# A change to a kernel

A Trainium2 kernel in Tile for eight cores. Each change is traced through the code before it is run; then its result is given, and at the end why.

## The inputs

From the reference program:

~~~python
kernel_name = 'mk_seq_postln_d1_jaxref_r4_da0119'
~~~

The reference program's inputs, by name, type and shape, before any split over the cores:

~~~text
L0_attn_x: bfloat16 [8, 512, 256]
L0_attn_sf_w: bfloat16 [256, 256]
L0_attn_sf_b: bfloat16 [256]
L0_attn_mask: bfloat16 [256, 256]
L0_attn_wq: bfloat16 [256, 256]
L0_attn_bq: bfloat16 [256]
L0_attn_wk: bfloat16 [256, 256]
L0_attn_bk: bfloat16 [256]
L0_attn_wv: bfloat16 [256, 256]
L0_attn_bv: bfloat16 [256]
L0_attn_wo: bfloat16 [256, 256]
L0_attn_bo: bfloat16 [256]
L0_attn_ff1_w: bfloat16 [1024, 256]
L0_attn_ff1_b: bfloat16 [1024]
L0_attn_ff2_w: bfloat16 [256, 1024]
L0_attn_ff2_b: bfloat16 [256]
L0_attn_g1: bfloat16 [256]
L0_attn_b1: bfloat16 [256]
L0_attn_g2: bfloat16 [256]
L0_attn_b2: bfloat16 [256]
L0_attn_g3: bfloat16 [256]
L0_attn_b3: bfloat16 [256]
L0_ffn_centroids: bfloat16 [8, 256]
L0_ffn_ln_g: bfloat16 [8, 256]
L0_ffn_ln_b: bfloat16 [8, 256]
L0_ffn_w1: bfloat16 [8, 1024, 256]
L0_ffn_b1: bfloat16 [8, 1024]
L0_ffn_w2: bfloat16 [8, 256, 1024]
L0_ffn_b2: bfloat16 [8, 256]
~~~

## The kernel

This version passes the check below.

~~~python
import numpy as np
import concourse.bass as bass
from concourse import mybir
from concourse.libnrt import PhysicalAddress, get_dma_mask_from_physical, logical_to_physical_core_id
F32 = mybir.dt.float32
BF = mybir.dt.bfloat16
F16 = mybir.dt.float16
ALU = mybir.AluOpType
ACTF = mybir.ActivationFunctionType
AX = mybir.AxisListType
ALL = ("core_a", "core_b", "hbm")
GROUPS = [list(range(8))]
CAP = 128
SP = 256
def input_shard_spec():
    return {
        "L0_attn_x": (ALL, None, None),
        "L0_attn_ff1_w": (ALL, None),
        "L0_attn_ff2_w": (None, ALL),
        "L0_ffn_w1": (ALL, None, None),
        "L0_ffn_w2": (ALL, None, None),
        "L0_ffn_ln_g": (ALL, None),
        "L0_ffn_ln_b": (ALL, None),
        "L0_ffn_b1": (ALL, None),
    }
def kernel(tc, ins, outs):
    nc = tc.nc
    I = {k.replace("L0_attn_", "").replace("L0_ffn_", "e_"): v[:] for k, v in ins.items()}
    out = outs[0]
    with (
        tc.sbuf_pool(name="keep", bufs=1) as kp,
        tc.sbuf_pool(name="work", bufs=2) as wk,
        tc.psum_pool(name="ps", bufs=1) as ps,
        tc.manual_schedule(engines={mybir.EngineType.PE, mybir.EngineType.DVE, mybir.EngineType.Activation}),
    ):
        ring = [list(range(8)), 0]
        def set_ring(ids):
            ring[0], ring[1] = ids, 0
        def bank(shape, dt, name):
            b = ring[0][ring[1] % len(ring[0])]
            ring[1] += 1
            return ps.tile(shape, dt, name=name, tag="b%d" % b)
        xb = kp.tile([128, 4, 256], BF, name="xb")
        xsrc = I["x"][0].rearrange("(t p) f -> p t f", p=128)
        def load_nat(name, eng):
            t = kp.tile([128, 2, 256], BF, name="n_" + name)
            eng.dma_start(out=t[:], in_=I[name].rearrange("(o p) i -> p o i", p=128))
            return t
        def load_vecs(tile_, names, eng):
            r0 = 0
            for n in names:
                src = I[n]
                src = src.rearrange("(r f) -> r f", f=128) if len(src.shape) == 1 else src.rearrange("e (r f) -> (e r) f", f=128)
                k = src.shape[0]
                eng.dma_start(out=tile_[r0:r0 + k, :], in_=src)
                r0 += k
        ident = kp.tile([128, 128], BF, name="ident")
        nc.gpsimd.memset(ident[:], 0.0)
        nc.gpsimd.affine_select(out=ident[:], in_=ident[:], pattern=[[-1, 128]], compare_op=ALU.not_equal,
                                fill=1.0, base=0, channel_multiplier=1)
        vr0 = kp.tile([4, 128], BF, name="vr0")
        load_vecs(vr0, ["g1", "b1"], nc.scalar)
        nc.sync.dma_start(out=xb[:, 0:2], in_=xsrc[:, 0:2])
        nc.sync.dma_start(out=xb[:, 2:4], in_=xsrc[:, 2:4])
        tc.keep_in_program_order(nc.scalar.preload_act_table(ACTF.Sqrt))
        sfw_n = load_nat("sf_w", nc.sync)
        msk_n = load_nat("mask", nc.sync)
        rowb = kp.tile([1, 4, 256], BF, name="rowb")
        nc.sync.dma_start(out=rowb[:, 0, :], in_=I["sf_b"].unsqueeze(0))
        wq_n = load_nat("wq", nc.sync)
        wk_n = load_nat("wk", nc.sync)
        wv_n = load_nat("wv", nc.sync)
        eps_t = kp.tile([128, 1], F32, name="eps_t")
        nc.gpsimd.memset(eps_t[:], 1e-5)
        ones1 = kp.tile([1, 128], BF, name="ones1")
        nc.gpsimd.memset(ones1[:], 1.0)
        vrA = kp.tile([8, 128], BF, name="vrA")
        load_vecs(vrA, ["g2", "b2", "bq", "bk"], nc.gpsimd)
        ARR = np.zeros((128, 16), np.float32)
        p = np.arange(128)
        ARR[:, 0] = ((p // 16) % 2 == 0)
        ARR[:, 1] = ((p // 16) % 2 == 1)
        for e in range(8):
            ARR[:, 2 + e] = e * SP + p
        cst_d = nc.inline_tensor(ARR)
        cst = kp.tile([128, 16], F32, name="cst")
        nc.gpsimd.dma_start(out=cst[:], in_=cst_d[:])
        vrB = kp.tile([24, 128], BF, name="vrB")
        load_vecs(vrB, ["e_ln_g", "e_ln_b", "e_b1", "g3", "b3", "ff1_b"], nc.gpsimd)
        w1_n = kp.tile([128, 8, 256], BF, name="w1_n", tag="A")
        nc.sync.dma_start(out=w1_n[:], in_=I["e_w1"][0].rearrange("(c p) d -> p c d", p=128))
        w2_n = kp.tile([128, 2, 1024], BF, name="w2_n", tag="B")
        nc.sync.dma_start(out=w2_n[:], in_=I["e_w2"][0].rearrange("(o p) f -> p o f", p=128))
        ff1_n = kp.tile([128, 256], BF, name="ff1_n")
        nc.sync.dma_start(out=ff1_n[:], in_=I["ff1_w"])
        ff2_n = kp.tile([128, 2, 128], BF, name="ff2_n")
        nc.sync.dma_start(out=ff2_n[:], in_=I["ff2_w"].rearrange("(o p) i -> p o i", p=128))
        nc.sync.dma_start(out=rowb[:, 1, :], in_=I["bv"].unsqueeze(0))
        wo_n = load_nat("wo", nc.sync)
        bo_bc = kp.tile([128, 256], BF, name="bo_bc")
        nc.sync.dma_start(out=bo_bc[:], in_=I["bo"].unsqueeze(0).broadcast_to([128, 256]))
        nc.sync.dma_start(out=rowb[:, 3, :], in_=I["ff2_b"].unsqueeze(0))
        cen_n = kp.tile([8, 256], BF, name="cen_n")
        nc.sync.dma_start(out=cen_n[:], in_=I["e_centroids"])
        eb2 = kp.tile([8, 256], BF, name="eb2")
        nc.sync.dma_start(out=eb2[:], in_=I["e_b2"])
        caus = kp.tile([128, 128], BF, name="caus")
        nc.gpsimd.memset(caus[:], 1.0)
        nc.gpsimd.affine_select(out=caus[:], in_=caus[:], pattern=[[1, 128]], compare_op=ALU.is_ge,
                                fill=0.0, base=0, channel_multiplier=-1)
        va = kp.tile([128, 4, 16, 32], BF, name="va")
        nc.gpsimd.memset(va[:, :, :, 17:32], 0.0)
        nc.gpsimd.memset(va[:, :, :, 16:17], 1.0)
        act_copy, dve_copy = nc.scalar.copy, nc.vector.tensor_copy
        def warm(n):
            if n:
                junk = bank([128, 4, 128], F32, "junk")
                for _ in range(n):
                    nc.tensor.matmul(junk[:], lhsT=ident[:], rhs=ident[:].unsqueeze(1).broadcast_to([128, 4, 128]),
                                     start=True, stop=True)
        def ln_stats(src_of, name):
            mv = wk.tile([128, 2, 2], F32, name="mv_" + name, bufs=2)
            sts = []
            for i in range(2):
                st = wk.tile([128, 6], F32, name="st", bufs=4)
                nc.vector.bn_stats(out=st[:], in_=src_of(i))
                sts.append(st)
            for i in range(2):
                nc.vector.bn_aggr(out=mv[:, i, :], in_=sts[i][:])
            return mv
        def ln_sd(mv, name):
            sd = wk.tile([128, 2], F32, name="sd_" + name, bufs=2)
            nc.scalar.activation(out=sd[:], in_=mv[:, :, 1], func=ACTF.Sqrt, bias=eps_t[:], scale=1.0)
            return sd
        def ln_apply(src_of, mv, sd, name):
            rs = wk.tile([128, 2], F32, name="rs_" + name, bufs=2)
            nc.vector.reciprocal(out=rs[:], in_=sd[:])
            xhs = []
            for i in range(2):
                xh = wk.tile([128, 256], BF, name="xh", bufs=4)
                nc.vector.tensor_scalar(out=xh[:], in0=src_of(i), scalar1=mv[:, i, 0:1], scalar2=rs[:, i:i + 1],
                                        op0=ALU.subtract, op1=ALU.mult)
                xhs.append(xh)
            return xhs
        def pair_T(xhs, dst, h, g, b, dve=True):
            trs = [bank([128, 256], BF, "tr") for _ in range(2)]
            for k in range(2):
                for i in range(2):
                    nc.tensor.transpose(out=trs[k][:, i * 128:(i + 1) * 128], in_=xhs[i][:, k * 128:(k + 1) * 128],
                                        identity=ident[:])
            def evac():
                for k in range(2):
                    d = dst[:, k, h * 256:(h + 1) * 256]
                    if k and dve:
                        nc.vector.tensor_scalar(out=d, in0=trs[k][:], scalar1=g(k), scalar2=b(k), op0=ALU.mult, op1=ALU.add)
                    else:
                        nc.scalar.activation(out=d, in_=trs[k][:], func=ACTF.Identity, scale=g(k), bias=b(k))
            return evac
        def weight_T(nat):
            tr = bank([128, 2, 256], BF, "trw")
            for k in range(2):
                for o in range(2):
                    nc.tensor.transpose(out=tr[:, k, o * 128:(o + 1) * 128], in_=nat[:, o, k * 128:(k + 1) * 128],
                                        identity=ident[:])
            return tr
        def weight_out(tr, name, copy):
            wt = kp.tile([128, 2, 256], BF, name="t_" + name)
            copy(out=wt[:], in_=tr[:])
            return wt
        def vec_T(rows, n):
            tr = bank([128, n], BF, "trv")
            nc.tensor.transpose(out=tr[:], in_=rows[:], identity=ident[0:n, 0:n])
            return tr
        def vec_out(tr, n, name):
            c = kp.tile([128, n], F32, name=name)
            nc.vector.tensor_copy(out=c[:], in_=tr[:])
            return c
        def bias_bank(brow, name):
            acc = bank([128, 2, 256], F32, name)
            nc.tensor.matmul(acc[:], lhsT=ones1[:], rhs=rowb[:, brow:brow + 1, :].broadcast_to([1, 2, 256]),
                             start=True, stop=True)
            return acc
        def add_mm(dst, lhsT, rhs):
            nc.tensor.matmul(dst, lhsT=lhsT, rhs=rhs, start=False, stop=True, skip_group_check=True)
        x1 = kp.tile([128, 4, 256], F32, name="x1", tag="G")
        lnT = kp.tile([128, 2, 512], BF, name="ln1T", tag="lnT_a")
        xp = lambda h: (lambda i: xb[:, 2 * h + i])
        x1p = lambda h: (lambda i: x1[:, 2 * h + i])
        warm(5)
        mv0 = ln_stats(xp(0), "a0")
        mv1 = ln_stats(xp(1), "a1")
        sd0, sd1 = ln_sd(mv0, "a0"), ln_sd(mv1, "a1")
        xh0 = ln_apply(xp(0), mv0, sd0, "a0")
        trv0 = vec_T(vr0, 4)
        g1c, b1c = (lambda k: c0[:, k:k + 1]), (lambda k: c0[:, 2 + k:3 + k])
        ev0 = pair_T(xh0, lnT, 0, g1c, b1c, dve=False)
        c0 = vec_out(trv0, 4, "c0")
        W_n = kp.tile([128, 2, 256], BF, name="W_n")
        nc.vector.tensor_tensor(out=W_n[:], in0=sfw_n[:], in1=msk_n[:], op=ALU.mult)
        xh1 = ln_apply(xp(1), mv1, sd1, "a1")
        trs = weight_T(W_n)
        sfT = weight_out(trs, "sf", dve_copy)
        ev1 = pair_T(xh1, lnT, 1, g1c, b1c)
        ev0()
        ev1()
        accs1 = [bias_bank(0, "acc") for _ in range(2)]
        s2 = []
        trq = weight_T(wq_n)
        for h in range(2):
            for i in range(2):
                t = 2 * h + i
                for k in range(2):
                    add_mm(accs1[h][:, i, :], lnT[:, k, t * 128:(t + 1) * 128], sfT[:, k, :])
        trk = weight_T(wk_n)
        trA = vec_T(vrA, 8)
        def x1_add(h):
            nc.vector.tensor_tensor(out=x1[:, 2 * h:2 * h + 2], in0=accs1[h][:], in1=xb[:, 2 * h:2 * h + 2], op=ALU.add)
        x1_add(0)
        mv0 = ln_stats(x1p(0), "b0")
        wqT = weight_out(trq, "wq", act_copy)
        sd0 = ln_sd(mv0, "b0")
        x1_add(1)
        xh0 = ln_apply(x1p(0), mv0, sd0, "b0")
        mv1 = ln_stats(x1p(1), "b1")
        cA = vec_out(trA, 8, "cA")
        wkT = weight_out(trk, "wk", act_copy)
        sd1 = ln_sd(mv1, "b1")
        xh1 = ln_apply(x1p(1), mv1, sd1, "b1")
        q4b = kp.tile([128, 2], F32, name="q4b")
        nc.vector.tensor_scalar(out=q4b[:], in0=cA[:, 4:6], scalar1=0.25, scalar2=None, op0=ALU.mult)
        kb1 = kp.tile([128, 2], F32, name="kb1")
        nc.vector.tensor_scalar(out=kb1[:], in0=cA[:, 6:8], scalar1=cst[:, 1:2], scalar2=None, op0=ALU.mult)
        ln2T = kp.tile([128, 2, 512], BF, name="ln2T", tag="lnT_b")
        g2c, b2c = (lambda k: cA[:, k:k + 1]), (lambda k: cA[:, 2 + k:3 + k])
        WL = 4096 + 16
        wp = kp.tile([128, WL], BF, name="wp", tag="D")
        w1t = kp.tile([128, 2, 1024], BF, name="w1t", tag="H")
        def w1_T(k):
            trb = bank([128, 1024], BF, "trb")
            for c in range(8):
                nc.tensor.transpose(out=trb[:, c * 128:(c + 1) * 128], in_=w1_n[:, c, k * 128:(k + 1) * 128],
                                    identity=ident[:])
            return trb
        def w1_block(k, copy):
            trb = w1_T(k)
            copy(out=w1t[:, k, :], in_=trb[:])
        def w2_T(h):
            trb = bank([128, 1024], BF, "trb2")
            for cc in range(4):
                for o in range(2):
                    c = 4 * h + cc
                    nc.tensor.transpose(out=trb[:, cc * 256 + o * 128:cc * 256 + (o + 1) * 128],
                                        in_=w2_n[:, o, c * 128:(c + 1) * 128], identity=ident[:])
            return trb
        def w2_block(h, copy):
            trb = w2_T(h)
            copy(out=wp[:, 2048 + h * 1024:2048 + (h + 1) * 1024], in_=trb[:])
        w1_block(0, act_copy)
        tb1 = w1_T(1)
        tb2 = w2_T(0)
        pair_T(xh0, ln2T, 0, g2c, b2c, dve=False)()
        pair_T(xh1, ln2T, 1, g2c, b2c)()
        dve_copy(out=w1t[:, 1, :], in_=tb1[:])
        dve_copy(out=wp[:, 2048:3072], in_=tb2[:])
        wvT = weight_out(weight_T(wv_n), "wv", dve_copy)
        ffp = kp.tile([128, 512], BF, name="ffp")
        def ff_block():
            trf = bank([128, 512], BF, "trf")
            for k in range(2):
                nc.tensor.transpose(out=trf[:, k * 128:(k + 1) * 128], in_=ff1_n[:, k * 128:(k + 1) * 128], identity=ident[:])
            for o in range(2):
                nc.tensor.transpose(out=trf[:, 256 + o * 128:256 + (o + 1) * 128], in_=ff2_n[:, o, :], identity=ident[:])
            nc.vector.tensor_copy(out=ffp[:], in_=trf[:])
        def w_finish():
            cB = vec_out(vec_T(vrB, 24), 24, "cB")
            for k in range(2):
                nc.gpsimd.tensor_scalar(out=wp[:, k * 1024:(k + 1) * 1024], in0=w1t[:, k, :], scalar1=cB[:, k:k + 1],
                                        scalar2=None, op0=ALU.mult)
            lbc = kp.tile([128, 2], BF, name="lbc")
            nc.vector.tensor_copy(out=lbc[:], in_=cB[:, 2:4])
            pb1 = bank([128, 8], F32, "pb1")
            for c in range(8):
                for k in range(2):
                    nc.tensor.matmul(pb1[:, c:c + 1], lhsT=w1t[:, k, c * 128:(c + 1) * 128], rhs=lbc[:, k:k + 1],
                                     start=(k == 0), stop=(k == 1))
            b1f = kp.tile([128, 8], F32, name="b1f")
            nc.vector.tensor_tensor(out=b1f[:], in0=pb1[:], in1=cB[:, 4:12], op=ALU.add)
            nc.vector.tensor_copy(out=wp[:, 4096:4104], in_=b1f[:])
            nc.vector.tensor_tensor(out=wp[:, 4104:4112], in0=b1f[:], in1=wp[:, 4096:4104], op=ALU.subtract)
            ffa = kp.tile([128, 8, 512], BF, name="ffa")
            wa = kp.tile([128, 8, WL], BF, name="wa")
            with tc.collective(replica_groups=GROUPS, shared_outs=[ffa[:], wa[:]], sems=2) as cc:
                m0, m1 = cc.sems
                inc0 = cc.remote_dma_broadcast_einops(ffa[:], ffp[:], remote_sem=m0, repeat="R p f -> S p R f")
                inc1 = cc.remote_dma_broadcast_einops(wa[:], wp[:], remote_sem=m1, repeat="R p f -> S p R f")
                cc.wait_inc(m0, inc0, acquire=[ffa[:]])
                cc.wait_inc(m1, inc1, acquire=[wa[:]])
            return cB, ffa, wa
        qT = kp.tile([128, 2, 512], BF, name="qT", tag="I")
        kTm = kp.tile([128, 2, 2, 512], BF, name="kTm", tag="F")
        def qk(o, which):
            pq = bank([128, 512], F32, "pq")
            for k in range(2):
                nc.tensor.matmul(pq[:], lhsT=(wqT if which == "q" else wkT)[:, k, o * 128:(o + 1) * 128], rhs=ln2T[:, k, :],
                                 start=(k == 0), stop=(k == 1))
            if which == "q":
                nc.scalar.activation(out=qT[:, o, :], in_=pq[:], func=ACTF.Identity, scale=0.25, bias=q4b[:, o:o + 1])
            elif which == "k0":
                nc.vector.tensor_scalar(out=kTm[:, 0, o, :], in0=pq[:], scalar1=cA[:, 6 + o:7 + o], scalar2=cst[:, 0:1],
                                        op0=ALU.add, op1=ALU.mult)
            else:
                nc.scalar.activation(out=kTm[:, 1, o, :], in_=pq[:], func=ACTF.Identity, scale=cst[:, 1:2],
                                     bias=kb1[:, o:o + 1])
        def v_proj(hh):
            pv = bias_bank(1, "pv")
            for i in range(2):
                t = 2 * hh + i
                for k in range(2):
                    add_mm(pv[:, i, :], ln2T[:, k, t * 128:(t + 1) * 128], wvT[:, k, :])
            nc.vector.tensor_copy(out=va[:, 2 * hh:2 * hh + 2, :, 0:16], in_=pv[:].rearrange("p t (h d) -> p t h d", d=16))
        ctxn = kp.tile([128, 4, 256], BF, name="ctxn")
        rounds = {}
        def open_round(r):
            att = kp.tile([128, 5120], BF, name="att", tag="att%d" % (r % 2))
            rounds[r] = (att[:, 0:2048].rearrange("p (h k q) -> p h k q", h=4, k=4),
                         att[:, 2048:4096].rearrange("p (h q) -> p h q", h=4),
                         att[:, 4096:5120].rearrange("p (j q) -> p j q", j=4))
        def score_mm(r, dst, j, kc, q0):
            c, par = r // 2, r % 2
            nc.tensor.matmul(dst, lhsT=kTm[32 * j:32 * j + 32, par, c, kc * 128:(kc + 1) * 128],
                             rhs=qT[32 * j:32 * j + 32, c, q0:q0 + dst.shape[1]], start=True, stop=True)
        def scores_diag(r):
            aD = rounds[r][0]
            dt = [bank([128, 4, 128], F32, "sd") for _ in range(4)]
            for kc in range(4):
                for j in range(4):
                    score_mm(r, dt[j][:, kc, :], j, kc, kc * 128)
            for j in range(4):
                nc.vector.scalar_tensor_tensor(out=aD[:, j], in0=dt[j][:], scalar=0.0,
                                               in1=caus[:].unsqueeze(1).broadcast_to([128, 4, 128]),
                                               op0=ALU.max, op1=ALU.mult)
        def scores_off(r, js):
            aO = rounds[r][1]
            ot = {j: bank([128, 512], F32, "so") for j in js}
            for kc, lo, hi in ((0, 0, 384), (2, 384, 512)):
                for j in js:
                    score_mm(r, ot[j][:, lo:hi], j, kc, (kc + 1) * 128)
            for j in js:
                nc.scalar.activation(out=aO[:, j], in_=ot[j][:], func=ACTF.Relu)
        def scores_kc1(r):
            aP = rounds[r][2]
            for j in range(4):
                pt = bank([128, 256], F32, "sp")
                score_mm(r, pt[:], j, 1, 256)
                nc.scalar.activation(out=aP[:, j], in_=pt[:], func=ACTF.Relu)
        def av(r, qcs, cx):
            aD, aO, aP = rounds[r]
            c, par = r // 2, r % 2
            for j in range(4):
                h = 8 * c + 2 * j + par
                for qi, qc in enumerate(qcs):
                    for kc in range(qc + 1):
                        if kc == qc:
                            lhs = aD[:, j, kc, :]
                        elif kc == 0:
                            lhs = aO[:, j, (qc - 1) * 128:qc * 128]
                        elif kc == 2:
                            lhs = aO[:, j, 384:512]
                        else:
                            lhs = aP[:, j, (qc - 2) * 128:(qc - 1) * 128]
                        nc.tensor.matmul(cx[:, qi, j, :], lhsT=lhs, rhs=va[:, kc, h, :], start=(kc == 0), stop=(kc == qc))
        def norm(r, qcs, cx):
            c, par, n = r // 2, r % 2, len(qcs)
            rec = wk.tile([128, n, 4, 1], F32, name="rec%d" % n, bufs=2)
            nc.vector.tensor_scalar(out=rec[:], in0=cx[:, :, :, 16:17], scalar1=1e-9, scalar2=None, op0=ALU.add)
            nc.vector.reciprocal(out=rec[:], in_=rec[:])
            dst = ctxn[:, qcs[0]:qcs[0] + n, c * 128:(c + 1) * 128].rearrange("p t (j s d) -> p t j s d", s=2, d=16)
            nc.vector.tensor_tensor(out=dst[:, :, :, par, :], in0=cx[:, :, :, 0:16],
                                    in1=rec[:].broadcast_to([128, n, 4, 16]), op=ALU.mult)
        def cx_tile(b, n):
            return ps.tile([128, n, 4, 32], F32, name="cx", tag="b%d" % b)
        ctxT = kp.tile([128, 2, 512], BF, name="ctxT")
        def ctx_T(c, hh):
            tr = bank([128, 2, 128], BF, "trc")
            for i in range(2):
                nc.tensor.transpose(out=tr[:, i, :], in_=ctxn[:, 2 * hh + i, c * 128:(c + 1) * 128], identity=ident[:])
            nc.scalar.copy(out=ctxT[:, c, hh * 256:(hh + 1) * 256].rearrange("p (t q) -> p t q", t=2), in_=tr[:])
        ALLQ = (0, 1, 2, 3)
        x1b = kp.tile([128, 4, 256], F32, name="x1b", tag="A")
        qk(0, "q")
        qk(0, "k0")
        qk(0, "k1")
        set_ring([0, 1, 2, 3, 4, 5, 6])
        open_round(0)
        scores_diag(0)
        scores_off(0, (0, 1, 2))
        v_proj(0)
        scores_off(0, (3,))
        scores_kc1(0)
        v_proj(1)
        for r in range(1, 4):
            open_round(r)
            scores_diag(r)
            scores_off(r, (0, 1, 2))
            cx = cx_tile(7, 4)
            av(r - 1, ALLQ, cx)
            if r == 1:
                qk(1, "q")
                qk(1, "k0")
                qk(1, "k1")
            if r == 2:
                woT = weight_out(weight_T(wo_n), "wo", dve_copy)
            if r == 3:
                ctx_T(0, 0)
                ctx_T(0, 1)
            scores_off(r, (3,))
            scores_kc1(r)
            norm(r - 1, ALLQ, cx)
            if r == 1:
                ff_block()
                w2_block(1, dve_copy)
                cB, ffa, wa = w_finish()
            else:
                warm(1)
        cxa, cxb = bank([128, 2, 4, 32], F32, "cxa"), bank([128, 2, 4, 32], F32, "cxb")
        av(3, (0, 1), cxa)
        norm(3, (0, 1), cxa)
        av(3, (2, 3), cxb)
        ctx_T(1, 0)
        norm(3, (2, 3), cxb)
        pacc = {}
        def wo_proj(h):
            for t in (2 * h, 2 * h + 1):
                pacc[t] = bank([128, 256], F32, "acc2")
                for c in range(2):
                    nc.tensor.matmul(pacc[t][:], lhsT=ctxT[:, c, t * 128:(t + 1) * 128], rhs=woT[:, c, :],
                                     start=(c == 0), stop=(c == 1))
        wo_proj(0)
        ctx_T(1, 1)
        wo_proj(1)
        for t in range(4):
            nc.gpsimd.tensor_tensor(out=x1b[:, t], in0=x1[:, t], in1=bo_bc[:], op=ALU.add)
        triu = kp.tile([128, 128], BF, name="triu")
        nc.gpsimd.memset(triu[:], 1.0)
        nc.gpsimd.affine_select(out=triu[:], in_=triu[:], pattern=[[1, 128]], compare_op=ALU.is_gt,
                                fill=0.0, base=0, channel_multiplier=-1)
        onesb = kp.tile([128, 128], BF, name="onesb")
        nc.gpsimd.memset(onesb[:], 1.0)
        onesh = kp.tile([128, 128], F16, name="onesh")
        nc.gpsimd.memset(onesh[:], 1.0)
        zrow = kp.tile([1, 512], BF, name="zrow")
        nc.gpsimd.memset(zrow[:], 0.0)
        identf = kp.tile([128, 128], F32, name="identf")
        nc.gpsimd.tensor_copy(out=identf[:], in_=ident[:])
        iotah = kp.tile([128, 8, CAP], F16, name="iotah")
        nc.gpsimd.iota(iotah[:], pattern=[[SP, 8], [1, CAP]], base=0, channel_multiplier=0,
                       allow_small_or_imprecise_dtypes=True)
        ecst = kp.tile([128, 4, 8], F32, name="ecst")
        nc.gpsimd.iota(ecst[:], pattern=[[0, 4], [SP, 8]], base=0, channel_multiplier=0,
                       allow_small_or_imprecise_dtypes=True)
        rev8 = kp.tile([128, 4, 8], F32, name="rev8")
        nc.gpsimd.iota(rev8[:], pattern=[[0, 4], [-1, 8]], base=8, channel_multiplier=0,
                       allow_small_or_imprecise_dtypes=True)
        x0f = kp.tile([128, 4, 256], F32, name="x0f")
        x2 = kp.tile([128, 4, 256], F32, name="x2")
        x2p = lambda h: (lambda i: x2[:, 2 * h + i])
        ln3T = kp.tile([128, 2, 512], BF, name="ln3T", tag="lnT_a")
        def x2_add(h):
            for t in (2 * h, 2 * h + 1):
                nc.vector.tensor_tensor(out=x2[:, t], in0=pacc[t][:], in1=x1b[:, t], op=ALU.add)
                nc.gpsimd.tensor_tensor(out=x0f[:, t], in0=xb[:, t], in1=x2[:, t], op=ALU.add)
        x2_add(0)
        mv0 = ln_stats(x2p(0), "c0")
        sd0 = ln_sd(mv0, "c0")
        x2_add(1)
        xh0 = ln_apply(x2p(0), mv0, sd0, "c0")
        mv1 = ln_stats(x2p(1), "c1")
        sd1 = ln_sd(mv1, "c1")
        xh1 = ln_apply(x2p(1), mv1, sd1, "c1")
        g3c, b3c = (lambda k: cB[:, 12 + k:13 + k]), (lambda k: cB[:, 14 + k:15 + k])
        f1b = lambda c: cB[:, 16 + c:17 + c]
        csum = kp.tile([8, 1], F32, name="csum")
        nc.vector.reduce_sum(out=csum[:], in_=cen_n[:], axis=AX.X)
        nc.vector.tensor_scalar(out=csum[:], in0=csum[:], scalar1=1.0 / 256, scalar2=None, op0=ALU.mult)
        cen_f = kp.tile([8, 256], F32, name="cen_f")
        nc.vector.tensor_scalar(out=cen_f[:], in0=cen_n[:], scalar1=csum[:], scalar2=None, op0=ALU.subtract)
        cT = kp.tile([128, 2, 8], F32, name="cT")
        def cen_T():
            trc = bank([128, 2, 8], F32, "trcen")
            for k in range(2):
                nc.tensor.transpose(out=trc[:, k, :], in_=cen_f[:, k * 128:(k + 1) * 128], identity=identf[0:8, 0:8])
            nc.scalar.copy(out=cT[:], in_=trc[:])
        set_ring([0, 1, 2, 3, 4, 5, 6])
        aff = ps.tile([128, 4, 8], F32, name="paff", tag="b7")
        warm(4)
        hT = kp.tile([128, 8, 512], BF, name="hT", tag="E")
        def ff1(h, cps):
            for cp in cps:
                ph = bank([128, 2, 256], F32, "ph")
                for ci in range(2):
                    c = 2 * cp + ci
                    for k in range(2):
                        nc.tensor.matmul(ph[:, ci, :], lhsT=ffa[:, c, k * 128:(k + 1) * 128],
                                         rhs=ln3T[:, k, h * 256:(h + 1) * 256], start=(k == 0), stop=(k == 1))
                for ci in range(2):
                    c = 2 * cp + ci
                    dst = hT[:, c, h * 256:(h + 1) * 256]
                    if cp % 2 == 0:
                        nc.scalar.activation(out=dst, in_=ph[:, ci, :], func=ACTF.Relu, bias=f1b(c))
                    else:
                        nc.vector.tensor_scalar(out=dst, in0=ph[:, ci, :], scalar1=f1b(c),
                                                scalar2=0.0, op0=ALU.add, op1=ALU.max)
        u = kp.tile([128, 4, 256], F32, name="u", tag="C")
        x2x = kp.tile([128, 4, 256], F32, name="x2x", tag="A")
        xg = kp.tile([128, 4, 256], BF, name="xg", tag="I")
        xT = kp.tile([128, 2, 512], F32, name="xT", tag="B")
        up = lambda h: (lambda i: u[:, 2 * h + i])
        def ff2(t):
            acc = bank([128, 256], F32, "acc3")
            nc.tensor.matmul(acc[:], lhsT=ones1[:], rhs=rowb[:, 3, :], start=True, stop=False)
            for c in range(8):
                nc.tensor.matmul(acc[:], lhsT=hT[:, c, t * 128:(t + 1) * 128], rhs=ffa[:, c, 256:512],
                                 start=False, stop=(c == 7))
            nc.vector.tensor_tensor(out=u[:, t], in0=acc[:], in1=x0f[:, t], op=ALU.add)
        def u_T(t):
            tr = bank([128, 2, 128], F32, "trx")
            for k in range(2):
                nc.tensor.transpose(out=tr[:, k, :], in_=u[:, t, k * 128:(k + 1) * 128], identity=identf[:])
            nc.scalar.copy(out=xT[:, :, t * 128:(t + 1) * 128], in_=tr[:])
        def raw_aff(t):
            for k in range(2):
                nc.tensor.matmul(aff[:, t, :], lhsT=xT[:, k, t * 128:(t + 1) * 128], rhs=cT[:, k, :],
                                 start=(k == 0), stop=(k == 1))
        r1 = kp.tile([128, 4], F32, name="r1")
        rr4 = kp.tile([128, 4], F32, name="rr4")
        post = {}
        def post_a(h):
            mv = ln_stats(up(h), "post%d" % h)
            post[h] = mv, ln_sd(mv, "post%d" % h)
        def post_b(h):
            mv, sd = post[h]
            r = r1[:, 2 * h:2 * h + 2]
            nc.vector.reciprocal(out=r, in_=sd[:])
            vv = wk.tile([128, 2], F32, name="vv", bufs=2)
            nc.vector.tensor_tensor(out=vv[:], in0=r, in1=r, op=ALU.mult)
            nc.vector.tensor_tensor(out=vv[:], in0=vv[:], in1=mv[:, :, 1], op=ALU.mult)
            sd2 = wk.tile([128, 2], F32, name="sd2", bufs=2)
            nc.scalar.activation(out=sd2[:], in_=vv[:], func=ACTF.Sqrt, bias=eps_t[:], scale=1.0)
            r2 = wk.tile([128, 2], F32, name="r2", bufs=2)
            nc.vector.tensor_scalar(out=r2[:], in0=r, scalar1=2.0, scalar2=None, op0=ALU.mult)
            for i in range(2):
                t = 2 * h + i
                nc.gpsimd.tensor_scalar(out=x2x[:, t], in0=u[:, t], scalar1=mv[:, i, 0:1], scalar2=r2[:, i:i + 1],
                                        op0=ALU.subtract, op1=ALU.mult)
            post[h] = mv, sd2
        def post_c(h):
            mv, sd2 = post[h]
            rr = rr4[:, 2 * h:2 * h + 2]
            nc.vector.reciprocal(out=rr, in_=sd2[:])
            nc.vector.tensor_tensor(out=rr, in0=rr, in1=r1[:, 2 * h:2 * h + 2], op=ALU.mult)
        def post_d(t):
            mv = post[t // 2][0]
            nc.vector.tensor_scalar(out=xg[:, t], in0=u[:, t], scalar1=mv[:, t % 2, 0:1], scalar2=rr4[:, t:t + 1],
                                    op0=ALU.subtract, op1=ALU.mult)
        pair_T(xh0, ln3T, 0, g3c, b3c)()
        ff1(0, (0, 1))
        pair_T(xh1, ln3T, 1, g3c, b3c)()
        ff1(0, (2, 3))
        ff1(1, (0, 1))
        cen_T()
        ff1(1, (2, 3))
        ff2(0)
        ff2(1)
        post_a(0)
        ff2(2)
        u_T(0)
        u_T(1)
        post_b(0)
        ff2(3)
        raw_aff(0)
        raw_aff(1)
        post_c(0)
        u_T(2)
        post_d(0)
        raw_aff(2)
        warm(1)
        u_T(3)
        post_a(1)
        post_d(1)
        raw_aff(3)
        post_b(1)
        warm(4)
        amax = kp.tile([128, 4, 1], F32, name="amax")
        nc.vector.reduce_max(out=amax[:], in_=aff[:], axis=AX.X)
        eq = kp.tile([128, 4, 8], F32, name="eq")
        nc.vector.tensor_tensor(out=eq[:], in0=aff[:], in1=amax[:].broadcast_to([128, 4, 8]), op=ALU.is_equal)
        nc.vector.tensor_tensor(out=eq[:], in0=eq[:], in1=rev8[:], op=ALU.mult)
        first = kp.tile([128, 4, 1], F32, name="first")
        nc.vector.reduce_max(out=first[:], in_=eq[:], axis=AX.X)
        oneh = kp.tile([128, 4, 8], BF, name="oneh")
        nc.vector.tensor_tensor(out=oneh[:], in0=rev8[:], in1=first[:].broadcast_to([128, 4, 8]), op=ALU.is_equal)
        pcum = bank([128, 4, 8], F32, "pcum")
        nc.tensor.matmul(pcum[:], lhsT=triu[:], rhs=oneh[:], start=True, stop=False)
        for t in range(3):
            m = 3 - t
            nc.tensor.matmul(pcum[:, t + 1:4, :], lhsT=onesb[:], rhs=oneh[:, t:t + 1, :].broadcast_to([128, m, 8]),
                             start=False, stop=(t == 2))
        warm(4)
        post_c(1)
        post_d(2)
        post_d(3)
        posn = kp.tile([128, 4, 8], F32, name="posn")
        nc.vector.scalar_tensor_tensor(out=posn[:], in0=pcum[:], scalar=float(SP - 1), in1=ecst[:], op0=ALU.min, op1=ALU.add)
        nc.vector.tensor_tensor(out=posn[:], in0=posn[:], in1=oneh[:], op=ALU.mult)
        slot = kp.tile([128, 4, 1], F32, name="slot")
        nc.vector.reduce_sum(out=slot[:], in_=posn[:], axis=AX.X)
        P = kp.tile([128, 4, 8, CAP], BF, name="P", tag="D")
        for h in range(2):
            for t in range(4):
                nc.vector.tensor_scalar(out=P[:, t, 4 * h:4 * h + 4], in0=iotah[:, 4 * h:4 * h + 4], scalar1=slot[:, t, :],
                                        scalar2=None, op0=ALU.is_equal)
        alin = kp.tile([128, 4], F32, name="alin")
        nc.gpsimd.tensor_tensor(out=alin[:], in0=amax[:].rearrange("p t o -> p (t o)"), in1=r1[:], op=ALU.mult)
        alpha = kp.tile([128, 4], F32, name="alpha")
        nc.scalar.activation(out=alpha[:], in_=alin[:], func=ACTF.Sigmoid)
        nc.scalar.preload_act_table(ACTF.Sqrt)
        ohT = kp.tile([8, 512], BF, name="ohT")
        set_ring([0, 1, 2, 3, 4, 5])
        accs = [ps.tile([128, 2, 256], F32, name="facc", tag="b%d" % i) for i in (6, 7)]
        xsT = kp.tile([128, 2, 8, CAP], BF, name="xsT", tag="F")
        def gather(h):
            pg = [bank([128, 4, CAP], F32, "pg") for _ in range(2)]
            for t in range(4):
                for k in range(2):
                    nc.tensor.matmul(pg[k][:], lhsT=xg[:, t, k * 128:(k + 1) * 128], rhs=P[:, t, 4 * h:4 * h + 4],
                                     start=(t == 0), stop=(t == 3))
            for k in range(2):
                (dve_copy if k else act_copy)(out=xsT[:, k, 4 * h:4 * h + 4], in_=pg[k][:])
        gather(0)
        gather(1)
        troh = bank([8, 512], BF, "troh")
        for t in range(4):
            nc.tensor.transpose(out=troh[:, t * 128:(t + 1) * 128], in_=oneh[:, t, :], identity=ident[:])
        nc.scalar.copy(out=ohT[:], in_=troh[:])
        b1a = kp.tile([128, 8, 8], F32, name="b1a")
        nc.vector.tensor_tensor(out=b1a[:], in0=wa[:, :, 4096:4104], in1=wa[:, :, 4104:4112], op=ALU.add)
        PT = kp.tile([128, 8, 512], BF, name="PT", tag="E")
        Y = kp.tile([128, 8, 256], BF, name="Y", tag="G")
        sb = kp.tile([128, 512], F16, name="sb")
        def slot_rows():
            psb = bank([128, 512], F32, "psb")
            for t in range(4):
                dg = wk.tile([128, 128], F16, name="dg", bufs=4)
                nc.vector.tensor_scalar(out=dg[:], in0=ident[:], scalar1=slot[:, t, :], scalar2=None, op0=ALU.mult)
                nc.tensor.matmul(psb[:, t * 128:(t + 1) * 128], lhsT=onesh[:], rhs=dg[:], start=True, stop=True)
            nc.scalar.copy(out=sb[:], in_=psb[:])
        def combine_init():
            for i in range(2):
                nc.tensor.matmul(accs[i][:].rearrange("p t f -> p (t f)"), lhsT=zrow[:, 0:128], rhs=zrow[:], start=True, stop=True)
                for j in range(2):
                    t = 2 * i + j
                    nc.tensor.matmul(accs[i][:, j, :], lhsT=ohT[:, t * 128:(t + 1) * 128], rhs=eb2[:], start=False, stop=True,
                                     skip_group_check=True)
        hts = {}
        def mm1(e):
            ht = wk.tile([128, 8, CAP], BF, name="ht", bufs=3)
            b1 = b1a[:, e]
            for g in range(2):
                ph = bank([128, 4, CAP], F32, "ph1")
                for cc in range(4):
                    c = 4 * g + cc
                    for k in range(2):
                        nc.tensor.matmul(ph[:, cc, :], lhsT=wa[:, e, k * 1024 + c * 128:k * 1024 + (c + 1) * 128],
                                         rhs=xsT[:, k, e, :], start=(k == 0), stop=(k == 1))
                for cc in range(4):
                    c = 4 * g + cc
                    if g == 0:
                        nc.scalar.activation(out=ht[:, c, :], in_=ph[:, cc, :], func=ACTF.Relu, bias=b1[:, c:c + 1])
                    else:
                        nc.vector.tensor_scalar(out=ht[:, c, :], in0=ph[:, cc, :], scalar1=b1[:, c:c + 1], scalar2=0.0,
                                                op0=ALU.add, op1=ALU.max)
            hts[e] = ht
        def mm2(e):
            py = bank([128, 256], F32, "py")
            for c in range(8):
                nc.tensor.matmul(py[:], lhsT=hts[e][:, c, :], rhs=wa[:, e, 2048 + c * 256:2048 + (c + 1) * 256],
                                 start=(c == 0), stop=(c == 7))
            nc.scalar.copy(out=Y[:, e, :], in_=py[:])
            nc.vector.tensor_scalar(out=PT[:, e, :], in0=sb[:], scalar1=cst[:, 2 + e:3 + e], scalar2=None,
                                    op0=ALU.is_equal)
        def comb(e):
            for t in range(4):
                nc.tensor.matmul(accs[t // 2][:, t % 2, :], lhsT=PT[:, e, t * 128:(t + 1) * 128], rhs=Y[:, e, :],
                                 start=False, stop=True, skip_group_check=True)
        mm1(0)
        mm1(1)
        slot_rows()
        combine_init()
        mm2(0)
        for e in range(2, 8):
            mm1(e)
            mm2(e - 1)
            comb(e - 2)
        comb(6)
        mm2(7)
        comb(7)
        ob = kp.tile([128, 4, 256], BF, name="ob", tag="H")
        og = [kp.tile([128, 2, 8, 256], BF, name="og", tag="att%d" % i) for i in range(2)]
        fin = {}
        def fin_a(t):
            z = wk.tile([128, 256], F32, name="z", bufs=3)
            nc.vector.scalar_tensor_tensor(out=z[:], in0=accs[t // 2][:, t % 2, :], scalar=alpha[:, t:t + 1], in1=x2x[:, t],
                                           op0=ALU.mult, op1=ALU.add)
            st = wk.tile([128, 6], F32, name="st", bufs=4)
            nc.vector.bn_stats(out=st[:], in_=z[:])
            mv = wk.tile([128, 2], F32, name="mvf", bufs=4)
            nc.vector.bn_aggr(out=mv[:], in_=st[:])
            sd = wk.tile([128, 1], F32, name="sdf", bufs=4)
            nc.scalar.activation(out=sd[:], in_=mv[:, 1:2], func=ACTF.Sqrt, bias=eps_t[:], scale=1.0)
            fin[t] = z, mv, sd
        def fin_b(t):
            z, mv, sd = fin[t]
            rs = wk.tile([128, 1], F32, name="rsf", bufs=4)
            nc.vector.reciprocal(out=rs[:], in_=sd[:])
            nc.vector.tensor_scalar(out=ob[:, t], in0=z[:], scalar1=mv[:, 0:1], scalar2=rs[:],
                                    op0=ALU.subtract, op1=ALU.mult)
        fin_a(0)
        for t in range(1, 4):
            fin_a(t)
            fin_b(t - 1)
        fin_b(3)
        dst = out.rearrange("r (t p) f -> t p r f", p=128)
        n_eng = None
        with tc.collective(replica_groups=GROUPS, shared_outs=[og[0][:], og[1][:]], sems=4) as cc:
            for arm in tc.SwitchCoreId([mybir.EngineType.Pool, mybir.EngineType.SP], n=256):
                rank = arm.logical % 8
                here = lambda r: logical_to_physical_core_id(arm.logical - rank + r, arm.node_id_4, trn_type="TRN2")
                if rank == 0:
                    cc.wait_entry_barrier(synchronizes=[og[0][:], og[1][:]])
                    for t in range(4):
                        nc.sync.dma_start(out=dst[t][:, 0], in_=ob[:, t])
                        n = sum(get_dma_mask_from_physical(here(r), here(0)).bit_count() for r in range(1, 8))
                        cc.wait_inc(cc.sems[t], n, acquire=[og[t // 2][:, t % 2]])
                        nc.sync.dma_start(out=dst[t][:, 1:8], in_=og[t // 2][:, t % 2, 1:8])
                else:
                    to = PhysicalAddress.from_phys(here(0), node_id=arm.node_id_4)
                    for t in range(4):
                        cc.remote_dma(og[t // 2][:, t % 2, rank], ob[:, t], remote_sem=cc.sems[t], pid=to.pnc,
                                      routing_id=to.rid, dma_engine_mask=get_dma_mask_from_physical(here(rank), here(0)))
~~~

## The check

Each version is built for the chip and then run in the instruction-level simulator with its race detector on. The run must end, and the outputs must be finite and agree with the reference within bounds. A version can fail by a data race, a semaphore race, a deadlock, NaN or inf, wrong values, a read of memory that it has not written, or a refusal by the build. The simulator fills memory that was never written with NaN and refuses most reads of bytes that still belong to an earlier tile. Tile gives a tile its slot at its first write; tiles of one tag take their slots in the order in which the code first writes them, while other ready work may be reordered; a deadlock over slots is found when the kernel is built. The race detector takes semaphore waits and drains, with what follows from them, as order. Queue order serves between TensorE's matmuls and transposes, except in the row-tile case below; on another engine it does not order a compute instruction's write after an earlier compute instruction's read, whatever the distance. It also counts as data races, when nothing orders them, two engines on one PSUM bank and 32-partition quadrant, reads included; two matmuls from different row tiles of one tiling mode into one bank and quadrant; and two Pool instructions in which different Q7 cores both read or both write the same 16 partitions, the cores being counted from each operand's start partition. A wait on an engine's compute instruction covers its earlier compute instructions. Most reads of SBUF or PSUM bytes last written under another tensor's name are refused, padding included.

## Change 1, to the kernel above

~~~diff
--- before.py
+++ after.py
@@ -599,26 +599,38 @@
         nc.vector.reduce_max(out=first[:], in_=eq[:], axis=AX.X)
         oneh = kp.tile([128, 4, 8], BF, name="oneh")
         nc.vector.tensor_tensor(out=oneh[:], in0=rev8[:], in1=first[:].broadcast_to([128, 4, 8]), op=ALU.is_equal)
-        pcum = bank([128, 4, 8], F32, "pcum")
-        nc.tensor.matmul(pcum[:], lhsT=triu[:], rhs=oneh[:], start=True, stop=False)
+        pcum = bank([128, 5, 8], F32, "pcum")
+        nc.tensor.matmul(pcum[:, 0:4], lhsT=triu[:], rhs=oneh[:], start=True, stop=False)
         for t in range(3):
             m = 3 - t
             nc.tensor.matmul(pcum[:, t + 1:4, :], lhsT=onesb[:], rhs=oneh[:, t:t + 1, :].broadcast_to([128, m, 8]),
                              start=False, stop=(t == 2))
+        for t in range(4):
+            nc.tensor.matmul(pcum[:, 4, :], lhsT=onesb[:], rhs=oneh[:, t, :], start=(t == 0), stop=(t == 3))
         warm(4)
         post_c(1)
         post_d(2)
         post_d(3)
         posn = kp.tile([128, 4, 8], F32, name="posn")
-        nc.vector.scalar_tensor_tensor(out=posn[:], in0=pcum[:], scalar=float(SP - 1), in1=ecst[:], op0=ALU.min, op1=ALU.add)
-        nc.vector.tensor_tensor(out=posn[:], in0=posn[:], in1=oneh[:], op=ALU.mult)
         slot = kp.tile([128, 4, 1], F32, name="slot")
-        nc.vector.reduce_sum(out=slot[:], in_=posn[:], axis=AX.X)
         P = kp.tile([128, 4, 8, CAP], BF, name="P", tag="D")
-        for h in range(2):
-            for t in range(4):
-                nc.vector.tensor_scalar(out=P[:, t, 4 * h:4 * h + 4], in0=iotah[:, 4 * h:4 * h + 4], scalar1=slot[:, t, :],
-                                        scalar2=None, op0=ALU.is_equal)
+        def to_slots(rank):
+            nc.vector.scalar_tensor_tensor(out=posn[:], in0=rank, scalar=float(SP - 1), in1=ecst[:], op0=ALU.min, op1=ALU.add)
+            nc.vector.tensor_tensor(out=posn[:], in0=posn[:], in1=oneh[:], op=ALU.mult)
+            nc.vector.reduce_sum(out=slot[:], in_=posn[:], axis=AX.X)
+        def one_hots():
+            for h in range(2):
+                for t in range(4):
+                    nc.vector.tensor_scalar(out=P[:, t, 4 * h:4 * h + 4], in0=iotah[:, 4 * h:4 * h + 4],
+                                            scalar1=slot[:, t, :], scalar2=None, op0=ALU.is_equal)
+        to_slots(pcum[:, 0:4])
+        one_hots()
+        ranks = kp.tile([128, 4, 8], F32, name="ranks")
+        over = kp.tile([1, 1], mybir.dt.int32, name="over")
+        nc.vector.tensor_copy(out=ranks[:], in_=pcum[:, 0:4])
+        most = kp.tile([1, 1], F32, name="most")
+        nc.vector.reduce_max(out=most[:], in_=pcum[0:1, 4, :], axis=AX.X)
+        nc.vector.tensor_scalar(out=over[:], in0=most[:], scalar1=float(CAP), scalar2=None, op0=ALU.is_gt)
         alin = kp.tile([128, 4], F32, name="alin")
         nc.gpsimd.tensor_tensor(out=alin[:], in0=amax[:].rearrange("p t o -> p (t o)"), in1=r1[:], op=ALU.mult)
         alpha = kp.tile([128, 4], F32, name="alpha")
@@ -701,9 +713,28 @@
             mm1(e)
             mm2(e - 1)
             comb(e - 2)
+        spill = {e: nc.engines[e].value_load(over[0:1, 0:1], min_val=0, max_val=1)
+                 for e in (mybir.EngineType.PE, mybir.EngineType.DVE, mybir.EngineType.Activation)}
         comb(6)
         mm2(7)
         comb(7)
+        for case in tc.Switch(spill, 2):
+            if case == 0:
+                continue
+            for _ in range(3):
+                low = kp.tile([128, 4, 8], F32, name="low")
+                nc.vector.tensor_scalar(out=ranks[:], in0=ranks[:], scalar1=float(-CAP), scalar2=None, op0=ALU.add)
+                nc.vector.tensor_scalar(out=low[:], in0=ranks[:], scalar1=0.0, scalar2=1024.0, op0=ALU.is_lt, op1=ALU.mult)
+                nc.vector.tensor_tensor(out=low[:], in0=low[:], in1=ranks[:], op=ALU.add)
+                to_slots(low[:])
+                one_hots()
+                gather(0)
+                gather(1)
+                slot_rows()
+                for e in range(8):
+                    mm1(e)
+                    mm2(e)
+                    comb(e)
         ob = kp.tile([128, 4, 256], BF, name="ob", tag="H")
         og = [kp.tile([128, 2, 8, 256], BF, name="og", tag="att%d" % i) for i in range(2)]
         fin = {}
~~~

### Trace

1. The hunks, in order.
 - Hunk 1a: `pcum` grows from [128,4,8] to [128,5,8] F32 in the same ring bank. The first group writes `pcum[:, 0:4]`, and four added matmuls write `pcum[:, 4, :]`.
 - Hunk 1b: the `posn`, `slot` and `P` code moves into `to_slots` and `one_hots`, each called once. New `kp` tiles are `ranks` [128,4,8] F32, `over` [1,1] int32 and `most` [1,1] F32, all written by VectorE.
 - Hunk 2a: `value_load` of `over` on PE, DVE and Activation, before `comb(6)`.
 - Hunk 2b: `tc.Switch(spill, 2)`. Case 1 runs three rounds over `low` (new tag), `ranks`, `posn`, `slot`, `P`, `xsT`, `sb`, `ht`, `dg`, `Y`, `PT`, `accs` and ring banks 0 to 5.

2. Does the second group in the `pcum` bank damage the first? The first group runs `triu` with start, then t=0 into columns 1:4, t=1 into 2:4, and t=2 into 3:4 with stop. Then `start=(t == 0)` on `pcum[:, 4, :]` clears the bank's written bits. The Trainium skill's PSUM page says that `first_mm` clears bits and not data, and that only an open group loses by it. The first group has received all its terms, so rows 0:4 keep their sums. In row 4, t=0 overwrites and sets the bits of its 8 columns, and t=1..3 add. The result is the token count per expert, the same on all 128 partitions, exact in fp32 up to 512.

3. Shapes: `onesb` is [128,128], `oneh[:, t, :]` is [128,8], and the output is [128,8]. Both inputs are BF. `onesb` is filled by Pool far earlier. The tile takes 160 bytes in one bank. These matmuls use the full array, so they are not in different row tiles.

4. Could VectorE read `pcum[:, 0:4]` while PE is writing row 4 of that bank? The addresses are disjoint, yet bank and quadrants are shared, which the check counts as a race. Tile, however, orders any same-bank pair of two engines within one tensor. The four PE writes precede `to_slots(pcum[:, 0:4])` in the code, so the read waits for the last of them. All later readers (`ranks`, `most`) are VectorE too.

5. Is the bank held long enough to form a cycle? `pcum` is now last read by the `reduce_max` into `most`, after `one_hots()`. `gather(0)` on PE needs `P` from `one_hots` in any case, and nothing on VectorE between `to_slots` and `most` needs a later PE result. `warm(4)` after the group takes the next ring bank, written after older tiles are released. No cycle arises.

6. Values of the flag: `most` reads `pcum[0:1, 4, :]`, 8 columns that have been written, and has one PSUM input. `over` is `most > 128`, giving 0 or 1 in int32, a 4-byte SBUF output at partition 0. An expert with 129 tokens has exclusive ranks 0..128, so 129 is the first count that overflows. The comparison is right.

7. The moved helpers: is the first call equal to the old code? `rank` is `pcum[:, 0:4]`, with the same min 255 and the same `ecst`. `posn`, `slot` and `P` are allocated once outside the functions, so every rewrite lands under the same name. `P` stays on tag "D" after `wp`, whose last reader is the broadcast.

8. `value_load`: each of three engines reads four bytes of `over`, written by VectorE long before. Tile places the semaphore wait, and for VectorE itself a same-engine read after a write needs one too, which Tile's dependency tracking supplies. Bounds are 0 and 1, matching `Switch(spill, 2)`. How the builder lowers `value_load` on PE is not in the printed lines.

9. Do the branch's engines match the dictionary? `to_slots` and `one_hots` use VectorE. `gather` uses PE, with `dve_copy` and `act_copy`. `slot_rows` uses VectorE, PE and `nc.scalar.copy`. `mm1` uses PE, scalar and vector, `mm2` the same three, and `comb` PE only. There is no Pool instruction and no DMA, so the three engines in `spill` cover everything.

10. Slots inside the branch. `low` is one tag with one buffer: three tiles, each used only by VectorE until `to_slots(low[:])`, so trip 2 follows the release of trip 1. `ht` has three buffers; before the switch, tiles 5, 6 and 7 hold them, and tile 7 is last read by `mm2(7)`, ahead of the switch. In the branch each `mm1(e)` is followed by `mm2(e)`. `dg` has 4 buffers read by `psb` matmuls. Ring banks 0..5 never meet `accs` on 6 and 7.

11. Rewrites against earlier reads in the branch: `PT[:, e]` and `Y[:, e]` are rewritten by `mm2(e)` after `comb(e)` of the previous pass; `xsT`, `P` and `sb` likewise. All are tracked tiles, so Tile emits the waits between VectorE, ScalarE and PE. If case 0 runs, the later `fin_a` reads `accs` after `comb(7)`. How the builder balances semaphore counts over the skipped case is not shown.

12. Values of the branch. Trip 1: rank 130 becomes 2, rank 5 becomes -123, and `low` is 2 and 901. `to_slots` gives e*256+2 and e*256+255. `iotah` holds e*256+0..127 and `cst` e*256+p, so 255 matches nothing. Trip 2: rank 130 is -126 and drops to 255; rank 300 becomes 44. Trip 3 covers ranks 384 to 511, and 512 tokens per core is the maximum. The largest slot, 2047, is exact in F16. `combine_init` is not repeated, so `eb2` enters once. With `start=False`, `comb` adds, since the bits of banks 6 and 7 stay set.

13. Could the branch alter a result that was passing? When some expert exceeds 128, the old code dropped tokens and this one adds them. 512 tokens over 8 experts average 64, and the old version agreed with the reference, so case 0 is the likely path.

14. Space. The larger items are `wa` 65792, `att` 20480, `D` 8224, and `ffa` and `E` 8192 each; with the rest, `kp` comes to about 188 KB and `wk` about 15 KB, near 203,000 bytes against about 212,800. Growth is about 320 bytes, so the margin stays above 5 KiB.

15. After the switch: `ob` on "H" and `og` on the `att` tags have earlier tenants, `w1t` and `att`, that the branch never touches. Each core may take its own case, and no remote semaphore sits inside the branch, so a slower core only delays core 0's waits.

16. Weighing: no certain fault was found. The riskiest new access is VectorE's read of `pcum[:, 0:4]` beside the PE writes of `pcum[:, 4, :]`; Tile's same-bank ordering closes it, with the writes ahead of `to_slots(pcum[:, 0:4])`. What remains is builder behaviour around `Switch` and `value_load`. The forecast is a pass.

Verdict before the run: it passes the check (chance of passing: 77 in 100).

### Result

The version passed the check.

## Why change 1 passed

A near version deadlocked:

~~~text
concourse.bass_interp.DeadlockException: Deadlock detected!
Tile pg_1234 (needed by I-1236, InstMatmult from kernel.py::643) is waiting for a slot of tag 'b3' of pool 'ps' (bufs=1); all of that tag's slots are held by pcum_1178.
If the tiles on a line above must be live at the same time, raise bufs= for their tag or give some of them another tag.
Core 0, ins I-1237, InstMatmult from kernel.py::643 deadlocked waiting for instruction I-1236, InstMatmult from kernel.py::643 to start in instruction I-1237
Core 0, ins I-1238, InstMatmult from kernel.py::643 deadlocked waiting for instruction I-1236, InstMatmult from kernel.py::643 to start in instruction I-1238
[cut]
~~~

From that version to this one:

~~~diff
--- before.py
+++ after.py
@@ -628,4 +628,8 @@
         ranks = kp.tile([128, 4, 8], F32, name="ranks")
         over = kp.tile([1, 1], mybir.dt.int32, name="over")
+        nc.vector.tensor_copy(out=ranks[:], in_=pcum[:, 0:4])
+        most = kp.tile([1, 1], F32, name="most")
+        nc.vector.reduce_max(out=most[:], in_=pcum[0:1, 4, :], axis=AX.X)
+        nc.vector.tensor_scalar(out=over[:], in0=most[:], scalar1=float(CAP), scalar2=None, op0=ALU.is_gt)
         alin = kp.tile([128, 4], F32, name="alin")
         nc.gpsimd.tensor_tensor(out=alin[:], in0=amax[:].rearrange("p t o -> p (t o)"), in1=r1[:], op=ALU.mult)
@@ -647,8 +651,4 @@
         gather(0)
         gather(1)
-        nc.vector.tensor_copy(out=ranks[:], in_=pcum[:, 0:4])
-        most = kp.tile([1, 1], F32, name="most")
-        nc.vector.reduce_max(out=most[:], in_=pcum[0:1, 4, :], axis=AX.X)
-        nc.vector.tensor_scalar(out=over[:], in0=most[:], scalar1=float(CAP), scalar2=None, op0=ALU.is_gt)
         troh = bank([8, 512], BF, "troh")
         for t in range(4):
~~~

The tightest place is the release of `pcum`. Counting the ring after `set_ring([0, 1, 2, 3, 4, 5, 6])`, `pcum` takes b3. `set_ring([0, 1, 2, 3, 4, 5])` then restarts the ring: `gather(0)` takes b0 and b1, `gather(1)` takes b2 and b3. So the k=1 `pg` of `gather(1)` needs the slot `pcum` holds, and each bank tag has `bufs=1`.

Here `pcum`'s last readers, the copy into `ranks` and the `reduce_max` into `most`, stand before both gathers. They need only finished matmuls, so VectorE frees b3.

In the near version both stood after `gather(1)`. VectorE, listed in `tc.manual_schedule`, would first run `dve_copy` of that `pg`. That copy waits for matmuls such as I-1236, which wait for b3, held by `pcum_1178`, whose release waits for readers behind the copy. The message names the slot, its holder and the waiting matmul; the VectorE leg is likely, as the text is cut.

The rule comes from the message and the check: a slot goes to the first writer only once the earlier tile is released. Code order on VectorE closes the cycle. That the builder refuses means nothing reached a chip.

The trace in hindsight. The forecast was right. Step 5 decided it: nothing on VectorE between `to_slots` and `most` "needs a later PE result". That is the condition the near version breaks. The step did not place `pcum` on b3 or see `gather(1)` return to b3, so it closed the risk without naming the rival tile, and step 16 ranked a different access as riskiest.

The numbers recount: 160 bytes, 901, -126, 44, 2047, 65792, 320.

The pass settles step 8, which left the lowering of `value_load` to unseen builder lines. For the semaphore counts that step 11 left open, it speaks only for the case that ran. Step 13's "case 0 is the likely path" is a guess; which case ran is not shown.

To carry over. When a change adds readers to a PSUM tile in a one-buffer bank ring, count the ring to the next tile on that bank. Check that the added reads stand, in their engine's fixed order, before any instruction that waits on that next tile.
